# A change to a kernel

A Trainium2 kernel in Tile for eight cores. Each change is traced through the code before it is run; then its result is given, and at the end why.

## The inputs

From the reference program:

~~~python
kernel_name = 'mk_xattn_ffn_d1_seqx_r4_c7e211'
~~~

The reference program's inputs, by name, type and shape, before any split over the cores:

~~~text
x: bfloat16 [4, 512, 1024]
ctx_4096: bfloat16 [4, 64, 1024]
L0_xattn_Wq: bfloat16 [1536, 1024]
L0_xattn_Wk: bfloat16 [384, 1024]
L0_xattn_Wv: bfloat16 [384, 1024]
L0_xattn_Wo: bfloat16 [1024, 1536]
L0_ffn_w_gate: bfloat16 [2752, 1024]
L0_ffn_w_up: bfloat16 [2752, 1024]
L0_ffn_w_down: bfloat16 [1024, 2752]
~~~

## The kernel

This version passes the check below.

~~~python
from contextlib import ExitStack
from concourse import mybir, bass
from concourse.masks import make_identity
from concourse.libnrt import PhysicalAddress, get_dma_mask_from_physical, logical_to_physical_core_id
BF = mybir.dt.bfloat16
F32 = mybir.dt.float32
I8 = mybir.dt.int8
ALU = mybir.AluOpType
AF = mybir.ActivationFunctionType
X = mybir.AxisListType.X
POOL = mybir.EngineType.Pool
SCALE = 96.0 ** -0.5
GROUPS = [list(range(8))]
def input_shard_spec():
    eight = ("core_a", "core_b", "hbm")
    return {
        "x": (("core_a", "core_b"), None, None),
        "ctx_4096": (("core_a", "core_b"), None, None),
        "L0_xattn_Wq": ("hbm", None),
        "L0_xattn_Wk": ("hbm", None),
        "L0_xattn_Wv": ("hbm", None),
        "L0_xattn_Wo": (eight, None),
        "L0_ffn_w_gate": (eight, None),
        "L0_ffn_w_up": (eight, None),
        "L0_ffn_w_down": (eight, None),
    }
def kernel(tc, ins, outs):
    nc = tc.nc
    out = outs[0]
    x, ctx = ins["x"], ins["ctx_4096"]
    Wq, Wk, Wv, Wo = (ins["L0_xattn_" + n] for n in ("Wq", "Wk", "Wv", "Wo"))
    Wg, Wu, Wd = (ins["L0_ffn_w_" + n] for n in ("gate", "up", "down"))
    V, S, G, T = nc.vector, nc.scalar, nc.gpsimd, nc.tensor
    es = ExitStack()
    P0 = es.enter_context(tc.sbuf_pool(name="p0", bufs=1))
    idt = P0.tile([128, 128], BF, name="idt")
    make_identity(nc, idt[:])
    half = P0.tile([128, 1], F32, name="half")
    G.memset(half[:], -0.5)
    gu_all = P0.tile([128, 2, 8, 8, 344], BF, name="gu_all")
    x1 = [P0.tile([128, 1024], F32, name="x1_%d" % c) for c in range(2)]
    xqT = [P0.tile([128, 8, 128], BF, name="xqT%d" % c) for c in range(2)]
    sx = [P0.tile([128, 1], F32, name="sx%d" % c) for c in range(2)]
    wsend = [P0.tile([128, 2752], BF, name="ws%d" % i) for i in range(2)]
    dsend = P0.tile([128, 22, 128], BF, name="dsend")
    def layernorm(pool, src, dst):
        st = pool.tile([128, 12], F32, name="bnst", bufs=3)
        mv = pool.tile([128, 4], F32, name="bnmv", bufs=3)
        V.bn_stats(st[:, 0:6], src[:, 0:512])
        V.bn_stats(st[:, 6:12], src[:, 512:1024])
        V.bn_aggr(mv[:, 0:2], st[:])
        V.tensor_scalar(mv[:, 2:3], mv[:, 1:2], 1e-5, None, ALU.add)
        G.tensor_tensor(mv[:, 3:4], mv[:, 2:3], half[:], ALU.pow)
        V.tensor_scalar(dst, src, mv[:, 0:1], mv[:, 3:4], ALU.subtract, ALU.mult)
    def absmax_scale(pool, am, s):
        n = s.shape[0]
        inv = pool.tile([128, 1], F32, name="inv", bufs=4)
        V.tensor_scalar(s, am, 1.0 / 127.0, 1e-8, ALU.mult, ALU.max)
        V.reciprocal(inv[0:n, :], s)
        return inv[0:n, :]
    def copy(eng, dst, src):
        if eng == "s":
            S.copy(dst, src)
        else:
            V.tensor_copy(dst, src)
    ae = ExitStack()
    A = ae.enter_context(tc.sbuf_pool(name="att", bufs=1))
    wo_all = A.tile([128, 8, 12, 128], BF, name="wo_all")
    aorecv = [A.tile([128, 12, 128], BF, name="aorecv%d" % c) for c in range(2)]
    wosend = A.tile([128, 12, 128], BF, name="wosend")
    qT = A.tile([128, 8, 512], BF, name="qT")
    kT = A.tile([128, 2, 576], BF, name="kT")
    v = A.tile([128, 4, 2, 97], BF, name="v")
    vc = A.tile([128, 2, 2, 97], BF, name="vc")
    xo = A.tile([128, 2, 1024], BF, name="xo")
    ee = ExitStack()
    E = ee.enter_context(tc.sbuf_pool(name="early", bufs=1, side="right"))
    PE1 = ee.enter_context(tc.psum_pool(name="ps1", bufs=1))
    pid = nc.sync.partition_id()
    G.memset(v[:, :, :, 96:97], 1.0)
    G.memset(vc[:], 0.0)
    G.memset(vc[0:64, 0, :, 96:97], 1.0)
    G.memset(vc[64:128, 1, :, 96:97], 1.0)
    G.memset(dsend[:, 21, :], 0.0)
    def nat(*parts):
        a = E.tile([128, 1024], BF, name="nat", bufs=8)
        for (r0, n, w, src) in parts:
            nc.sync.dma_start(out=a[r0:r0 + n, 0:w], in_=src)
        return a
    def bank():
        return PE1.tile([128, 512], F32, name="bk", bufs=8)
    def transpose_blocks(mk, src, rows, dst, ncol=8, evict="s"):
        t = mk()[:].bitcast(BF).rearrange("p (k r) -> p k r", k=8)
        for k in range(ncol):
            T.transpose(t[:, k, 0:rows], src[0:rows, k * 128:(k + 1) * 128], idt[0:rows, 0:rows])
        copy(evict, dst, t[:, 0:ncol, 0:rows])
    xnT = E.tile([128, 8, 640], BF, name="xnT")
    wkT = E.tile([128, 8, 192], BF, name="wkT")
    wvT = E.tile([128, 8, 192], BF, name="wvT")
    def xtile(t):
        a = nat((0, 128, 1024, x[0, t * 128:(t + 1) * 128, :]))
        layernorm(E, a, a[:])
        transpose_blocks(bank, a, 128, xnT[:, :, t * 128:(t + 1) * 128], evict="vs"[t % 2])
    def load_kv(W, wT):
        for g in range(2):
            a = nat((0, 96, 1024, W[g * 96:(g + 1) * 96, :]))
            transpose_blocks(bank, a, 96, wT[:, :, g * 96:(g + 1) * 96])
    xtile(0)
    xtile(1)
    cx = nat((0, 64, 1024, ctx[0]), (64, 64, 1024, ctx[0]))
    transpose_blocks(bank, cx, 128, xnT[:, :, 512:640])
    xtile(2)
    load_kv(Wk, wkT)
    xtile(3)
    psc = bank()
    for g in range(2):
        ps = bank()
        lt = [wkT[:, k, g * 96:g * 96 + 96] for k in range(8)]
        for k in range(8):
            T.matmul(ps[0:96, :], lhsT=lt[k], rhs=xnT[:, k, 0:512], start=k == 0, stop=k == 7)
        for k in range(8):
            T.matmul(psc[0:96, g * 64:g * 64 + 64], lhsT=lt[k], rhs=xnT[:, k, 512:576], start=k == 0, stop=k == 7)
        V.tensor_copy(kT[0:96, g, 0:512], ps[0:96, :])
    V.tensor_copy(kT[0:96, :, 512:576], psc[0:96, 0:128].rearrange("p (g n) -> p g n", g=2))
    load_kv(Wv, wvT)
    def q_chunk(g, j):
        r0 = (4 * g + 3) * 96 + 32 * j
        a = nat((0, 96, 1024, Wq[(4 * g + j) * 96:(4 * g + j + 1) * 96, :]), (96, 32, 1024, Wq[r0:r0 + 32, :]))
        wT = E.tile([128, 8, 128], BF, name="wT", bufs=2)
        transpose_blocks(bank, a, 128, wT[:])
        ps = bank()
        for k in range(8):
            T.matmul(ps[:], lhsT=wT[:, k, :], rhs=xnT[:, k, 0:512], start=k == 0, stop=k == 7)
        S.activation(qT[0:96, 4 * g + j, :], ps[0:96, :], AF.Copy, scale=SCALE)
        V.tensor_scalar(qT[32 * j:32 * j + 32, 4 * g + 3, :], ps[96:128, :], SCALE, None, ALU.mult)
    def scales(a, rows, widths):
        am = E.tile([128, 4], F32, name="wam", bufs=4)
        for i, (t, w) in enumerate(zip(a, widths)):
            V.tensor_reduce(out=am[0:rows, i:i + 1], in_=t[0:rows, 0:w], axis=X, op=ALU.max, apply_absolute_value=True)
        if len(a) > 1:
            V.tensor_reduce(out=am[0:rows, 3:4], in_=am[0:rows, 0:len(a)], axis=X, op=ALU.max)
        m = am[0:rows, 3:4] if len(a) > 1 else am[0:rows, 0:1]
        s = am[0:rows, 3:4]
        return s, absmax_scale(E, m, s)
    def requant(a, rows, n, s, inv):
        i8 = E.tile([128, 1024], I8, name="wi8", bufs=1)
        S.activation(i8[0:rows, 0:n], a[0:rows, 0:n], AF.Copy, scale=inv)
        dq = E.tile([128, 1024], BF, name="wdq", bufs=2)
        V.tensor_scalar(dq[0:rows, 0:n], i8[0:rows, 0:n], s, None, ALU.mult)
        return dq
    cc_cm = tc.collective(
        replica_groups=GROUPS,
        shared_outs=[wo_all[:], gu_all[:, 0], gu_all[:, 1], aorecv[0][:], aorecv[1][:]], sems=5)
    cc = cc_cm.__enter__()
    def prep_wo():
        w0 = nat((0, 128, 1024, Wo[:, 0:1024]))
        w1 = nat((0, 128, 512, Wo[:, 1024:1536]))
        transpose_blocks(bank, w0, 128, wosend[:, 0:8, :], evict="v")
        transpose_blocks(bank, w1, 128, wosend[:, 8:12, :], ncol=4)
        i_wo = cc.remote_dma_broadcast_einops(
            wo_all[:].rearrange("p r k o -> p r (k o)"), wosend[:].rearrange("p k o -> p (k o)"),
            remote_sem=cc.sems[0], repeat="R p f -> S p R f")
        cc.wait_inc(cc.sems[0], i_wo, acquire=[wo_all[:]])
    def prep_gu(wi, W, t):
        snd = wsend[wi][:].rearrange("p (k r) -> p k r", k=8)
        rows = 128 if t < 2 else 88
        a = nat((0, rows, 1024, W[t * 128:t * 128 + rows, :]))
        s, inv = scales([a], rows, [1024])
        dq = requant(a, rows, 1024, s, inv)
        transpose_blocks(bank, dq, rows, snd[:, :, t * 128:t * 128 + rows], evict="sv"[t % 2])
        if t == 2:
            inc = cc.remote_dma_broadcast_einops(
                gu_all[:, wi].rearrange("p r k o -> p r (k o)"), wsend[wi][:],
                remote_sem=cc.sems[1 + wi], repeat="R p f -> S p R f")
            cc.wait_inc(cc.sems[1 + wi], inc, acquire=[gu_all[:, wi]])
    for t in range(5):
        ps = bank()
        for k in range(8):
            T.matmul(ps[:, 0:192], lhsT=xnT[:, k, t * 128:(t + 1) * 128], rhs=wvT[:, k, :], start=k == 0, stop=k == 7)
        pv = ps[:, 0:192].rearrange("p (g d) -> p g d", g=2)
        if t < 4:
            S.copy(v[:, t, :, 0:96], pv)
        else:
            S.copy(vc[0:64, 0, :, 0:96], pv[0:64])
            S.copy(vc[64:128, 1, :, 0:96], pv[64:128])
    for j in range(3):
        q_chunk(0, j)
        prep_gu(0, Wg, j)
    for j in range(3):
        q_chunk(1, j)
        prep_gu(1, Wu, j)
    prep_wo()
    for c in range(2):
        nc.sync.dma_start(out=xo[:, c, :], in_=x[0, bass.ds((pid % 2) * 128 + c * 256, 128), :])
    dn = [nat((0, 128, w, Wd[:, c0:c0 + w])) for (c0, w) in ((0, 1024), (1024, 1024), (2048, 704))]
    s, inv = scales(dn, 128, (1024, 1024, 704))
    for i, w in enumerate((1024, 1024, 704)):
        dq = requant(dn[i], 128, w, s, inv)
        t = bank()[:].bitcast(BF).rearrange("p (k r) -> p k r", k=8)
        nb = w // 128
        for k in range(nb):
            T.transpose(t[:, k, :], dq[:, k * 128:(k + 1) * 128], idt[:])
        copy("sv"[i % 2], dsend[:, 8 * i:8 * i + nb, :], t[:, 0:nb, :])
        if i == 2:
            T.transpose(t[0:64, nb, :], dq[:, 640:704], idt[:])
            S.copy(dsend[0:64, 21, :], t[0:64, nb, :])
    ee.close()
    le = ExitStack()
    L = le.enter_context(tc.sbuf_pool(name="late", bufs=1, side="right", reuse_waits="tile"))
    PS = le.enter_context(tc.psum_pool(name="ps2", bufs=1, reuse_waits="tile"))
    aosend = [L.tile([128, 2, 6, 128], BF, name="aosend%d" % c) for c in range(2)]
    pairs = [(q, g, hp) for q in range(4) for g in range(2) for hp in range(2)]
    sc, at, atT, pvt, osb = {}, {}, {}, {}, {}
    def scores(i):
        q, g, hp = pairs[i]
        ps = sc[i] = PS.tile([128, 1536], F32, name="sc", bufs=2)
        nm = L.tile([128, 2], F32, name="nm", bufs=4)
        a = at[i] = L.tile([128, 1152], BF, name="at", bufs=3)
        lt = [qT[0:96, 4 * g + 2 * hp + e, q * 128:(q + 1) * 128] for e in range(2)]
        T.matmul(ps[:, 0:512], lhsT=lt[0], rhs=kT[0:96, g, 0:512], start=True, stop=True)
        T.matmul(ps[:, 512:576], lhsT=lt[0], rhs=kT[0:96, g, 512:576], start=True, stop=True)
        T.matmul(ps[:, 960:1024], lhsT=lt[1], rhs=kT[0:96, g, 512:576], start=True, stop=True)
        T.matmul(ps[:, 1024:1536], lhsT=lt[1], rhs=kT[0:96, g, 0:512], start=True, stop=True)
        for e in range(2):
            win = ps[:, 0:576] if e == 0 else ps[:, 960:1536]
            V.tensor_reduce(out=nm[:, e:e + 1], in_=win, axis=X, op=ALU.max, negate=True)
            S.activation(a[:, e * 576:(e + 1) * 576], win, AF.Exp, bias=nm[:, e:e + 1])
    def trans(i, gi=None):
        a = at[i] if i < n else None
        spare = sc[min(i, n - 1)][:].bitcast(BF)
        cx = spare[:, 1152:1280]
        ob = spare[:, 1280:1664]
        if a:
            mm = PS.tile([128, 8, 128], BF, name="mm", bufs=1)
            o = atT[i] = L.tile([128, 9, 128], BF, name="atT", bufs=2)
            T.transpose(cx, a[:, 512:640], idt[:])
            for b in range(8):
                T.transpose(mm[:, b, :], a[:, (b + b // 4) * 128:(b + b // 4 + 1) * 128], idt[:])
        if gi is not None:
            for j in range(3):
                T.transpose(ob[:, j * 128:(j + 1) * 128], osb[gi][:, j * 128:(j + 1) * 128], idt[:])
        if a:
            V.tensor_copy(o[:, 0:5, :], mm[:, 0:5, :])
            S.copy(o[:, 5:8, :], mm[:, 5:8, :])
            S.copy(o[:, 8, :], cx)
        if gi is not None:
            q, g, _ = pairs[2 * gi]
            S.copy(aosend[q // 2][:, q % 2, 3 * g:3 * g + 3, :], ob.rearrange("p (j t) -> p j t", j=3))
    def pvs(i):
        q, g, hp = pairs[i]
        if hp == 0:
            pvt[i // 2] = PS.tile([128, 512], F32, name="pv", bufs=1)
        p = pvt[i // 2]
        for e in range(2):
            o = p[:, (2 * hp + e) * 97:(2 * hp + e + 1) * 97]
            for b in range(4):
                T.matmul(o, lhsT=atT[i][:, 4 * e + b, :], rhs=v[:, b, g, :], start=b == 0, stop=False)
            T.matmul(o, lhsT=atT[i][:, 8, :], rhs=vc[:, e, g, :], start=False, stop=True)
        if hp == 1:
            o4 = p[:, 0:388].rearrange("p (h d) -> p h d", h=4)
            rc = L.tile([128, 4, 1], F32, name="rc", bufs=2)
            V.reciprocal(rc[:], o4[:, :, 96:97])
            ob = osb[i // 2] = L.tile([128, 384], BF, name="osb", bufs=2)
            V.tensor_tensor(ob[:].rearrange("p (h d) -> p h d", h=4), o4[:, :, 0:96], rc[:].to_broadcast([128, 4, 96]), ALU.mult)
    def exchange(c):
        for arm in tc.SwitchCoreId([POOL], n=256):
            r = arm.logical % 8
            h = r % 2
            for tgt, par in ((r ^ 1, 1 - h), (r, h)):
                phys = logical_to_physical_core_id(arm.logical - r + tgt, arm.node_id_4, trn_type="TRN2")
                pa = PhysicalAddress.from_phys(phys, node_id=arm.node_id_4)
                cc.remote_dma(aorecv[c][:, 6 * h:6 * h + 6, :], aosend[c][:, par], remote_sem=cc.sems[3 + c],
                              pid=pa.pnc, routing_id=pa.rid,
                              dma_engine_mask=get_dma_mask_from_physical(arm.pa.phys, phys))
        cc.wait_inc(cc.sems[3 + c], 32, acquire=[aorecv[c][:]])
    def wo_proj(c):
        ps = PS.tile([128, 1536], F32, name="sc", bufs=2)
        for hf in range(2):
            hs = slice(hf * 512, (hf + 1) * 512)
            for kk in range(12):
                T.matmul(ps[:, hs], lhsT=aorecv[c][:, kk, :], rhs=wo_all[:, 4 * hf:4 * hf + 4, kk, :],
                         start=kk == 0, stop=kk == 11)
            V.tensor_tensor(x1[c][:, hs], ps[:, hs], xo[:, c, hs], ALU.add)
    xq = {}
    def ln2(c):
        xc = L.tile([128, 1024], F32, name="xc", bufs=1)
        layernorm(L, x1[c], xc[:])
        am = L.tile([128, 1], F32, name="xam", bufs=2)
        V.tensor_reduce(out=am[:], in_=xc[:], axis=X, op=ALU.max, apply_absolute_value=True)
        inv = absmax_scale(L, am[:], sx[c][:])
        i8 = L.tile([128, 1024], I8, name="xi8", bufs=1)
        S.activation(i8[:], xc[:], AF.Copy, scale=inv)
        xq[c] = L.tile([128, 1024], BF, name="xq", bufs=2)
        V.tensor_copy(xq[c][:], i8[:])
    def xq_trans(c):
        mk = lambda: PS.tile([128, 512], F32, name="mm", bufs=1)
        transpose_blocks(mk, xq[c], 128, xqT[c][:], evict="v")
    n = len(pairs)
    with tc.manual_schedule(engines={mybir.EngineType.PE}):
        scores(0)
        for i in range(n + 2):
            if i + 1 < n:
                scores(i + 1)
            gi = (i - 3) // 2 if i >= 3 and i % 2 == 1 else None
            trans(i, gi)
            if gi is not None and gi % 4 == 3:
                exchange(gi // 4)
            if 1 <= i <= n:
                pvs(i - 1)
        wo_proj(0)
        ln2(0)
        wo_proj(1)
        ln2(1)
        xq_trans(0)
        xq_trans(1)
    cc_cm.__exit__(None, None, None)
    le.close()
    ae.close()
    F = es.enter_context(tc.sbuf_pool(name="ffn", bufs=1, reuse_waits="tile"))
    PF = es.enter_context(tc.psum_pool(name="ps3", bufs=1, reuse_waits="tile"))
    down_all = F.tile([128, 8, 22, 128], BF, name="down_all")
    with tc.collective(replica_groups=GROUPS, shared_outs=[down_all[:]], sems=1) as c2:
        inc = c2.remote_dma_broadcast_einops(
            down_all[:].rearrange("p r k o -> p r (k o)"), dsend[:].rearrange("p k o -> p (k o)"),
            remote_sem=c2.sems[0], repeat="R p f -> S p R f")
        c2.wait_inc(c2.sems[0], inc, acquire=[down_all[:]])
    hq = {}
    def gate_up(c):
        h = F.tile([128, 2752], F32, name="h", bufs=2)
        hm = F.tile([128, 8], F32, name="hm", bufs=2)
        for R in range(8):
            ps = PF.tile([128, 1024], F32, name="gu", bufs=3)
            for wi in range(2):
                for k in range(8):
                    T.matmul(ps[:, wi * 512:wi * 512 + 344], lhsT=xqT[c][:, k, :], rhs=gu_all[:, wi, R, k, :],
                             start=k == 0, stop=k == 7)
            sil = F.tile([128, 344], F32, name="sil", bufs=2)
            S.activation(sil[:], ps[:, 0:344], AF.Silu, scale=sx[c][:])
            hs = h[:, R * 344:(R + 1) * 344]
            V.scalar_tensor_tensor(hs, ps[:, 512:856], sx[c][:], sil[:], ALU.mult, ALU.mult)
            V.tensor_reduce(out=hm[:, R:R + 1], in_=hs, axis=X, op=ALU.max, apply_absolute_value=True)
        am = F.tile([128, 1], F32, name="ham", bufs=2)
        sh = F.tile([128, 1], F32, name="sh", bufs=2)
        V.tensor_reduce(out=am[:], in_=hm[:], axis=X, op=ALU.max)
        inv = absmax_scale(F, am[:], sh[:])
        q = F.tile([128, 2816], BF, name="hq", bufs=1)
        G.memset(q[:, 2752:2816], 0.0)
        for (c0, w) in ((0, 1024), (1024, 1024), (2048, 704)):
            i8 = F.tile([128, 1024], I8, name="hi8", bufs=2)
            S.activation(i8[:, 0:w], h[:, c0:c0 + w], AF.Copy, scale=inv)
            V.tensor_copy(q[:, c0:c0 + w], i8[:, 0:w])
        hq[c] = (q, sh)
    def down(c, w, done):
        q, sh = hq[c]
        hqT = F.tile([128, 22, 128], BF, name="hqT", bufs=2)
        mk = lambda: PF.tile([128, 512], F32, name="mm", bufs=2)
        for i, (c0, nb) in enumerate(((0, 8), (8, 8), (16, 6))):
            transpose_blocks(mk, q[:, c0 * 128:(c0 + nb) * 128], 128, hqT[:, c0:c0 + nb, :], ncol=nb, evict="vsv"[i])
        y = F.tile([128, 1024], BF, name="y", bufs=2)
        for p in range(1024 // w):
            hs = slice(p * w, (p + 1) * w)
            ps = PF.tile([128, 512], F32, name="gu", bufs=3)
            for k in range(22):
                T.matmul(ps[:, 0:w], lhsT=hqT[:, k, :], rhs=down_all[:, p * w // 128:(p + 1) * w // 128, k, :],
                         start=k == 0, stop=k == 21)
            V.scalar_tensor_tensor(y[:, hs], ps[:, 0:w], sh[:], x1[c][:, hs], ALU.mult, ALU.add)
            done(y, hs)
    gate_up(0)
    gate_up(1)
    fin = gu_all[:].rearrange("p a r k o -> p (a r k o)")[:, 0:16384].rearrange("p (c r d) -> p c r d", c=2, r=8)
    with tc.collective(replica_groups=GROUPS, shared_outs=[fin], sems=6) as c3:
        def send(c, sem):
            def f(y, hs):
                sm = sem.pop(0)
                for arm in tc.SwitchCoreId([POOL], n=256):
                    r = arm.logical % 8
                    phys = logical_to_physical_core_id(arm.logical - r, arm.node_id_4, trn_type="TRN2")
                    pa = PhysicalAddress.from_phys(phys, node_id=arm.node_id_4)
                    full = get_dma_mask_from_physical(arm.pa.phys, phys)
                    bits = [e for e in range(16) if full >> e & 1][:8]
                    c3.remote_dma(fin[:, c, r, hs], y[:, hs], remote_sem=sm, pid=pa.pnc, routing_id=pa.rid,
                                  dma_engine_mask=sum(1 << e for e in bits))
                    if r == 0:
                        c3.wait_inc(sm, 64, acquire=[fin[:, c, :, hs]])
                for r in range(8):
                    t0 = (2 * c + r % 2) * 128
                    [nc.sync, nc.scalar][r % 2].dma_start(out=out[r // 2, t0:t0 + 128, hs], in_=fin[:, c, r, hs])
            return f
        down(0, 512, send(0, list(c3.sems[0:2])))
        down(1, 256, send(1, list(c3.sems[2:6])))
    es.close()
~~~

## The check

Each version is built for the chip and then run in the instruction-level simulator with its race detector on. The run must end, and the outputs must be finite and agree with the reference within bounds. A version can fail by a data race, a semaphore race, a deadlock, NaN or inf, wrong values, a read of memory that it has not written, or a refusal by the build. The simulator fills memory that was never written with NaN and refuses most reads of bytes that still belong to an earlier tile. Tile gives a tile its slot at its first write; tiles of one tag take their slots in the order in which the code first writes them, while other ready work may be reordered; a deadlock over slots is found when the kernel is built.

## Change 1, to the kernel above

~~~diff
--- before.py
+++ after.py
@@ -37,7 +37,7 @@
     make_identity(nc, idt[:])
     half = P0.tile([128, 1], F32, name="half")
     G.memset(half[:], -0.5)
-    gu_all = P0.tile([128, 2, 8, 8, 344], BF, name="gu_all")
+    gu_all = [P0.tile([128, 8, 8, 344], BF, name="gu_all%d" % i) for i in range(2)]
     x1 = [P0.tile([128, 1024], F32, name="x1_%d" % c) for c in range(2)]
     xqT = [P0.tile([128, 8, 128], BF, name="xqT%d" % c) for c in range(2)]
     sx = [P0.tile([128, 1], F32, name="sx%d" % c) for c in range(2)]
@@ -66,7 +66,7 @@
     ae = ExitStack()
     A = ae.enter_context(tc.sbuf_pool(name="att", bufs=1))
     wo_all = A.tile([128, 8, 12, 128], BF, name="wo_all")
-    aorecv = [A.tile([128, 12, 128], BF, name="aorecv%d" % c) for c in range(2)]
+    aorecv = [A.tile([128, 1536], BF, name="aorecv%d" % c) for c in range(2)]
     wosend = A.tile([128, 12, 128], BF, name="wosend")
     qT = A.tile([128, 8, 512], BF, name="qT")
     kT = A.tile([128, 2, 576], BF, name="kT")
@@ -82,8 +82,10 @@
     G.memset(vc[0:64, 0, :, 96:97], 1.0)
     G.memset(vc[64:128, 1, :, 96:97], 1.0)
     G.memset(dsend[:, 21, :], 0.0)
-    def nat(*parts):
-        a = E.tile([128, 1024], BF, name="nat", bufs=8)
+    scratch = gu_all[1][:].rearrange("p r k o -> p (r k o)")
+    def slot(i):
+        return scratch[:, i * 1024:(i + 1) * 1024]
+    def load(a, *parts):
         for (r0, n, w, src) in parts:
             nc.sync.dma_start(out=a[r0:r0 + n, 0:w], in_=src)
         return a
@@ -97,21 +99,35 @@
     xnT = E.tile([128, 8, 640], BF, name="xnT")
     wkT = E.tile([128, 8, 192], BF, name="wkT")
     wvT = E.tile([128, 8, 192], BF, name="wvT")
+    xt = [load(slot(t), (0, 128, 1024, x[0, t * 128:(t + 1) * 128, :])) for t in range(2)]
+    cx = load(slot(4), (0, 64, 1024, ctx[0]), (64, 64, 1024, ctx[0]))
+    xt += [load(slot(t), (0, 128, 1024, x[0, t * 128:(t + 1) * 128, :])) for t in range(2, 4)]
+    wkv = [load(slot(5 + 2 * i + g), (0, 96, 1024, W[g * 96:(g + 1) * 96, :])) for i, W in enumerate((Wk, Wv)) for g in range(2)]
+    wq = []
+    for i in range(6):
+        g, j = i // 3, i % 3
+        r0 = (4 * g + 3) * 96 + 32 * j
+        wq.append(load(slot(9 + i), (0, 96, 1024, Wq[(4 * g + j) * 96:(4 * g + j + 1) * 96, :]), (96, 32, 1024, Wq[r0:r0 + 32, :])))
+    wo_nat = load(E.tile([128, 1536], BF, name="wo_nat"), (0, 128, 1536, Wo[:, :]))
+    gu_nat = [[load(E.tile([128, 1024], BF, name="gun%d%d" % (wi, t)), (0, 128 if t < 2 else 88, 1024, W[t * 128:min(344, t * 128 + 128), :]))
+               for t in range(3)] for wi, W in enumerate((Wg, Wu))]
+    dn_nat = load(E.tile([128, 2752], BF, name="dn"), (0, 128, 2752, Wd[:, :]))
+    for c in range(2):
+        nc.sync.dma_start(out=xo[:, c, :], in_=x[0, bass.ds((pid % 2) * 128 + c * 256, 128), :])
     def xtile(t):
-        a = nat((0, 128, 1024, x[0, t * 128:(t + 1) * 128, :]))
-        layernorm(E, a, a[:])
+        a = xt[t]
+        layernorm(E, a, a)
         transpose_blocks(bank, a, 128, xnT[:, :, t * 128:(t + 1) * 128], evict="vs"[t % 2])
-    def load_kv(W, wT):
+    def prep_kv(i, wT):
         for g in range(2):
-            a = nat((0, 96, 1024, W[g * 96:(g + 1) * 96, :]))
-            transpose_blocks(bank, a, 96, wT[:, :, g * 96:(g + 1) * 96])
+            transpose_blocks(bank, wkv[2 * i + g], 96, wT[:, :, g * 96:(g + 1) * 96])
     xtile(0)
     xtile(1)
-    cx = nat((0, 64, 1024, ctx[0]), (64, 64, 1024, ctx[0]))
     transpose_blocks(bank, cx, 128, xnT[:, :, 512:640])
     xtile(2)
-    load_kv(Wk, wkT)
     xtile(3)
+    prep_kv(0, wkT)
+    prep_kv(1, wvT)
     psc = bank()
     for g in range(2):
         ps = bank()
@@ -122,12 +138,9 @@
             T.matmul(psc[0:96, g * 64:g * 64 + 64], lhsT=lt[k], rhs=xnT[:, k, 512:576], start=k == 0, stop=k == 7)
         V.tensor_copy(kT[0:96, g, 0:512], ps[0:96, :])
     V.tensor_copy(kT[0:96, :, 512:576], psc[0:96, 0:128].rearrange("p (g n) -> p g n", g=2))
-    load_kv(Wv, wvT)
     def q_chunk(g, j):
-        r0 = (4 * g + 3) * 96 + 32 * j
-        a = nat((0, 96, 1024, Wq[(4 * g + j) * 96:(4 * g + j + 1) * 96, :]), (96, 32, 1024, Wq[r0:r0 + 32, :]))
-        wT = E.tile([128, 8, 128], BF, name="wT", bufs=2)
-        transpose_blocks(bank, a, 128, wT[:])
+        wT = slot(15 + 3 * g + j).rearrange("p (k r) -> p k r", k=8)
+        transpose_blocks(bank, wq[3 * g + j], 128, wT)
         ps = bank()
         for k in range(8):
             T.matmul(ps[:], lhsT=wT[:, k, :], rhs=xnT[:, k, 0:512], start=k == 0, stop=k == 7)
@@ -148,15 +161,9 @@
         dq = E.tile([128, 1024], BF, name="wdq", bufs=2)
         V.tensor_scalar(dq[0:rows, 0:n], i8[0:rows, 0:n], s, None, ALU.mult)
         return dq
-    cc_cm = tc.collective(
-        replica_groups=GROUPS,
-        shared_outs=[wo_all[:], gu_all[:, 0], gu_all[:, 1], aorecv[0][:], aorecv[1][:]], sems=5)
-    cc = cc_cm.__enter__()
     def prep_wo():
-        w0 = nat((0, 128, 1024, Wo[:, 0:1024]))
-        w1 = nat((0, 128, 512, Wo[:, 1024:1536]))
-        transpose_blocks(bank, w0, 128, wosend[:, 0:8, :], evict="v")
-        transpose_blocks(bank, w1, 128, wosend[:, 8:12, :], ncol=4)
+        transpose_blocks(bank, wo_nat[:, 0:1024], 128, wosend[:, 0:8, :], evict="v")
+        transpose_blocks(bank, wo_nat[:, 1024:1536], 128, wosend[:, 8:12, :], ncol=4)
         i_wo = cc.remote_dma_broadcast_einops(
             wo_all[:].rearrange("p r k o -> p r (k o)"), wosend[:].rearrange("p k o -> p (k o)"),
             remote_sem=cc.sems[0], repeat="R p f -> S p R f")
@@ -164,15 +171,15 @@
     def prep_gu(wi, W, t):
         snd = wsend[wi][:].rearrange("p (k r) -> p k r", k=8)
         rows = 128 if t < 2 else 88
-        a = nat((0, rows, 1024, W[t * 128:t * 128 + rows, :]))
+        a = gu_nat[wi][t]
         s, inv = scales([a], rows, [1024])
         dq = requant(a, rows, 1024, s, inv)
         transpose_blocks(bank, dq, rows, snd[:, :, t * 128:t * 128 + rows], evict="sv"[t % 2])
         if t == 2:
             inc = cc.remote_dma_broadcast_einops(
-                gu_all[:, wi].rearrange("p r k o -> p r (k o)"), wsend[wi][:],
+                gu_all[wi][:].rearrange("p r k o -> p r (k o)"), wsend[wi][:],
                 remote_sem=cc.sems[1 + wi], repeat="R p f -> S p R f")
-            cc.wait_inc(cc.sems[1 + wi], inc, acquire=[gu_all[:, wi]])
+            cc.wait_inc(cc.sems[1 + wi], inc, acquire=[gu_all[wi][:]])
     for t in range(5):
         ps = bank()
         for k in range(8):
@@ -183,16 +190,17 @@
         else:
             S.copy(vc[0:64, 0, :, 0:96], pv[0:64])
             S.copy(vc[64:128, 1, :, 0:96], pv[64:128])
-    for j in range(3):
-        q_chunk(0, j)
-        prep_gu(0, Wg, j)
-    for j in range(3):
-        q_chunk(1, j)
-        prep_gu(1, Wu, j)
+    for i in range(6):
+        q_chunk(i // 3, i % 3)
+    cc_cm = tc.collective(
+        replica_groups=GROUPS,
+        shared_outs=[wo_all[:], gu_all[0][:], gu_all[1][:], aorecv[0][:], aorecv[1][:]], sems=5)
+    cc = cc_cm.__enter__()
     prep_wo()
-    for c in range(2):
-        nc.sync.dma_start(out=xo[:, c, :], in_=x[0, bass.ds((pid % 2) * 128 + c * 256, 128), :])
-    dn = [nat((0, 128, w, Wd[:, c0:c0 + w])) for (c0, w) in ((0, 1024), (1024, 1024), (2048, 704))]
+    for wi, W in enumerate((Wg, Wu)):
+        for t in range(3):
+            prep_gu(wi, W, t)
+    dn = [dn_nat[:, c0:c0 + w] for (c0, w) in ((0, 1024), (1024, 1024), (2048, 704))]
     s, inv = scales(dn, 128, (1024, 1024, 704))
     for i, w in enumerate((1024, 1024, 704)):
         dq = requant(dn[i], 128, w, s, inv)
@@ -208,9 +216,11 @@
     le = ExitStack()
     L = le.enter_context(tc.sbuf_pool(name="late", bufs=1, side="right", reuse_waits="tile"))
     PS = le.enter_context(tc.psum_pool(name="ps2", bufs=1, reuse_waits="tile"))
-    aosend = [L.tile([128, 2, 6, 128], BF, name="aosend%d" % c) for c in range(2)]
+    aosend = [L.tile([128, 768], BF, name="aosend%d" % q) for q in range(4)]
     pairs = [(q, g, hp) for q in range(4) for g in range(2) for hp in range(2)]
-    sc, at, atT, pvt, osb = {}, {}, {}, {}, {}
+    sc, at, atT, mp = {}, {}, {}, {}
+    def mp_tile():
+        return PS.tile([128, 512], F32, name="mp", bufs=2)
     def scores(i):
         q, g, hp = pairs[i]
         ps = sc[i] = PS.tile([128, 1536], F32, name="sc", bufs=2)
@@ -225,43 +235,34 @@
             win = ps[:, 0:576] if e == 0 else ps[:, 960:1536]
             V.tensor_reduce(out=nm[:, e:e + 1], in_=win, axis=X, op=ALU.max, negate=True)
             S.activation(a[:, e * 576:(e + 1) * 576], win, AF.Exp, bias=nm[:, e:e + 1])
-    def trans(i, gi=None):
-        a = at[i] if i < n else None
-        spare = sc[min(i, n - 1)][:].bitcast(BF)
-        cx = spare[:, 1152:1280]
-        ob = spare[:, 1280:1664]
-        if a:
-            mm = PS.tile([128, 8, 128], BF, name="mm", bufs=1)
-            o = atT[i] = L.tile([128, 9, 128], BF, name="atT", bufs=2)
-            T.transpose(cx, a[:, 512:640], idt[:])
-            for b in range(8):
-                T.transpose(mm[:, b, :], a[:, (b + b // 4) * 128:(b + b // 4 + 1) * 128], idt[:])
-        if gi is not None:
-            for j in range(3):
-                T.transpose(ob[:, j * 128:(j + 1) * 128], osb[gi][:, j * 128:(j + 1) * 128], idt[:])
-        if a:
-            V.tensor_copy(o[:, 0:5, :], mm[:, 0:5, :])
-            S.copy(o[:, 5:8, :], mm[:, 5:8, :])
-            S.copy(o[:, 8, :], cx)
-        if gi is not None:
-            q, g, _ = pairs[2 * gi]
-            S.copy(aosend[q // 2][:, q % 2, 3 * g:3 * g + 3, :], ob.rearrange("p (j t) -> p j t", j=3))
+    def trans(i):
+        a = at[i]
+        mp[i] = mp_tile()
+        m0 = mp[i][:].bitcast(BF)[:, 0:512].rearrange("p (b t) -> p b t", b=4)
+        m1 = sc[i][:].bitcast(BF)[:, 2048:2688].rearrange("p (b t) -> p b t", b=5)
+        o = atT[i] = L.tile([128, 9, 128], BF, name="atT", bufs=2)
+        for b in range(9):
+            T.transpose(m0[:, b, :] if b < 4 else m1[:, b - 4, :], a[:, b * 128:(b + 1) * 128], idt[:])
+        S.copy(o[:, 0:4, :], m0)
+        V.tensor_copy(o[:, 4:9, :], m1)
     def pvs(i):
         q, g, hp = pairs[i]
-        if hp == 0:
-            pvt[i // 2] = PS.tile([128, 512], F32, name="pv", bufs=1)
-        p = pvt[i // 2]
+        p = mp[i][:, 256:450]
         for e in range(2):
-            o = p[:, (2 * hp + e) * 97:(2 * hp + e + 1) * 97]
+            o = p[:, e * 97:(e + 1) * 97]
             for b in range(4):
-                T.matmul(o, lhsT=atT[i][:, 4 * e + b, :], rhs=v[:, b, g, :], start=b == 0, stop=False)
-            T.matmul(o, lhsT=atT[i][:, 8, :], rhs=vc[:, e, g, :], start=False, stop=True)
-        if hp == 1:
-            o4 = p[:, 0:388].rearrange("p (h d) -> p h d", h=4)
-            rc = L.tile([128, 4, 1], F32, name="rc", bufs=2)
-            V.reciprocal(rc[:], o4[:, :, 96:97])
-            ob = osb[i // 2] = L.tile([128, 384], BF, name="osb", bufs=2)
-            V.tensor_tensor(ob[:].rearrange("p (h d) -> p h d", h=4), o4[:, :, 0:96], rc[:].to_broadcast([128, 4, 96]), ALU.mult)
+                T.matmul(o, lhsT=atT[i][:, 5 * e + b, :], rhs=v[:, b, g, :], start=b == 0, stop=False)
+            T.matmul(o, lhsT=atT[i][:, 4, :], rhs=vc[:, e, g, :], start=False, stop=True)
+        o2 = p.rearrange("p (h d) -> p h d", h=2)
+        rc = L.tile([128, 2, 1], F32, name="rc", bufs=2)
+        V.reciprocal(rc[:], o2[:, :, 96:97])
+        hd = (4 * g + 2 * hp) * 96
+        if i % 2:
+            for e in range(2):
+                S.activation(aosend[q][:, hd + e * 96:hd + e * 96 + 96], o2[:, e, 0:96], AF.Copy, scale=rc[:, e, :])
+        else:
+            V.tensor_tensor(aosend[q][:, hd:hd + 192].rearrange("p (h d) -> p h d", h=2), o2[:, :, 0:96],
+                            rc[:].to_broadcast([128, 2, 96]), ALU.mult)
     def exchange(c):
         for arm in tc.SwitchCoreId([POOL], n=256):
             r = arm.logical % 8
@@ -269,21 +270,24 @@
             for tgt, par in ((r ^ 1, 1 - h), (r, h)):
                 phys = logical_to_physical_core_id(arm.logical - r + tgt, arm.node_id_4, trn_type="TRN2")
                 pa = PhysicalAddress.from_phys(phys, node_id=arm.node_id_4)
-                cc.remote_dma(aorecv[c][:, 6 * h:6 * h + 6, :], aosend[c][:, par], remote_sem=cc.sems[3 + c],
+                cc.remote_dma(aorecv[c][:, 768 * h:768 * h + 768], aosend[2 * c + par][:], remote_sem=cc.sems[3 + c],
                               pid=pa.pnc, routing_id=pa.rid,
                               dma_engine_mask=get_dma_mask_from_physical(arm.pa.phys, phys))
         cc.wait_inc(cc.sems[3 + c], 32, acquire=[aorecv[c][:]])
     def wo_proj(c):
+        aoT = L.tile([128, 12, 128], BF, name="aoT", bufs=2)
+        transpose_blocks(mp_tile, aorecv[c][:, 0:1024], 128, aoT[:, 0:8, :], evict="v")
+        transpose_blocks(mp_tile, aorecv[c][:, 1024:1536], 128, aoT[:, 8:12, :], ncol=4)
         ps = PS.tile([128, 1536], F32, name="sc", bufs=2)
         for hf in range(2):
             hs = slice(hf * 512, (hf + 1) * 512)
             for kk in range(12):
-                T.matmul(ps[:, hs], lhsT=aorecv[c][:, kk, :], rhs=wo_all[:, 4 * hf:4 * hf + 4, kk, :],
+                T.matmul(ps[:, hs], lhsT=aoT[:, kk, :], rhs=wo_all[:, 4 * hf:4 * hf + 4, kk, :],
                          start=kk == 0, stop=kk == 11)
             V.tensor_tensor(x1[c][:, hs], ps[:, hs], xo[:, c, hs], ALU.add)
     xq = {}
     def ln2(c):
-        xc = L.tile([128, 1024], F32, name="xc", bufs=1)
+        xc = L.tile([128, 1024], F32, name="xc", bufs=2)
         layernorm(L, x1[c], xc[:])
         am = L.tile([128, 1], F32, name="xam", bufs=2)
         V.tensor_reduce(out=am[:], in_=xc[:], axis=X, op=ALU.max, apply_absolute_value=True)
@@ -293,20 +297,20 @@
         xq[c] = L.tile([128, 1024], BF, name="xq", bufs=2)
         V.tensor_copy(xq[c][:], i8[:])
     def xq_trans(c):
-        mk = lambda: PS.tile([128, 512], F32, name="mm", bufs=1)
-        transpose_blocks(mk, xq[c], 128, xqT[c][:], evict="v")
+        transpose_blocks(mp_tile, xq[c], 128, xqT[c][:], evict="v")
     n = len(pairs)
     with tc.manual_schedule(engines={mybir.EngineType.PE}):
         scores(0)
-        for i in range(n + 2):
-            if i + 1 < n:
-                scores(i + 1)
-            gi = (i - 3) // 2 if i >= 3 and i % 2 == 1 else None
-            trans(i, gi)
-            if gi is not None and gi % 4 == 3:
-                exchange(gi // 4)
-            if 1 <= i <= n:
+        scores(1)
+        for i in range(n + 1):
+            if i < n:
+                trans(i)
+            if i > 0:
                 pvs(i - 1)
+                if i % 8 == 0:
+                    exchange(i // 8 - 1)
+            if i + 2 < n:
+                scores(i + 2)
         wo_proj(0)
         ln2(0)
         wo_proj(1)
@@ -332,7 +336,7 @@
             ps = PF.tile([128, 1024], F32, name="gu", bufs=3)
             for wi in range(2):
                 for k in range(8):
-                    T.matmul(ps[:, wi * 512:wi * 512 + 344], lhsT=xqT[c][:, k, :], rhs=gu_all[:, wi, R, k, :],
+                    T.matmul(ps[:, wi * 512:wi * 512 + 344], lhsT=xqT[c][:, k, :], rhs=gu_all[wi][:, R, k, :],
                              start=k == 0, stop=k == 7)
             sil = F.tile([128, 344], F32, name="sil", bufs=2)
             S.activation(sil[:], ps[:, 0:344], AF.Silu, scale=sx[c][:])
@@ -367,7 +371,7 @@
             done(y, hs)
     gate_up(0)
     gate_up(1)
-    fin = gu_all[:].rearrange("p a r k o -> p (a r k o)")[:, 0:16384].rearrange("p (c r d) -> p c r d", c=2, r=8)
+    fin = gu_all[0][:].rearrange("p r k o -> p (r k o)")[:, 0:16384].rearrange("p (c r d) -> p c r d", c=2, r=8)
     with tc.collective(replica_groups=GROUPS, shared_outs=[fin], sems=6) as c3:
         def send(c, sem):
             def f(y, hs):
~~~

### Trace

1. The hunks, in order.
- `gu_all` becomes two tiles `[128, 8, 8, 344]`.
- `aorecv` becomes `[128, 1536]`.
- `nat` (8 slots) and `wT` (2 slots) go. `slot(i)`, a view of 1024 columns of `gu_all[1]`, and `load` replace them. `wo_nat`, six `gun..` tiles and `dn` are new in `early`.
- All loads, `xo` included, are issued up front, and `prep_kv` for both K and V precedes the K matmuls.
- `tc.collective(...)` is entered after all six `q_chunk` calls. `prep_wo` then comes before the `prep_gu` calls.
- `aosend` becomes four `[128, 768]` tiles. Tag `mp` (2 banks) replaces `mm` and `pv`.
- `trans`, `pvs`, `exchange`, `wo_proj` and the loop are rewritten. `xc` gets 2 slots and `fin` views `gu_all[0]`.

2. Scratch bounds. One `gu_all[1]` row holds 8·8·344 = 22016 elements. The slots in use are x 0–3, ctx 4, K/V 5–8 (`5 + 2 * i + g`), Wq 9–14 and the transposed Wq 15–20 (`15 + 3 * g + j`). The top is 21·1024 = 21504. No index repeats, so no load overwrites a live slot.

3. Who writes the scratch before each read? x and Wq slots are filled on 128 rows (Wq as 96 + 32), ctx as 64 + 64. K/V slots hold 96 rows, and `transpose_blocks(bank, wkv[...], 96, ...)` reads `src[0:96]`. The third gate/up tile holds 344 − 256 = 88 rows, and `rows` is 88 there. `dn_nat` and `wo_nat` are full. Nothing unwritten is read.

4. Can a peer's broadcast land in `gu_all[1]` while this core still reads `slot(20)`? The broadcast into `gu_all[wi]` is issued inside `cc`, which names `gu_all[1][:]` in `shared_outs` and is entered after the six `q_chunk` calls. The last scratch reads are traced before that entry, so the declared buffer has earlier accessors for the entry to follow. The printed code has a second instance of this handover: `fin` lies over `gu_all` bytes that `gate_up(1)` reads, and only the `c3` entry separates them. The lowering of the entry is not printed; the textual order and the declaration are both right.

5. SBUF space is close to the limit, so bytes per partition, with small tiles rounded to 32.
- `p0`: 256 + 32 + 88064 + 8192 + 4096 + 64 + 11008 + 5632 = 117344.
- `att`: 24576 + 6144 + 3072 + 8192 + 2304 + 1568 + 800 + 4096 = 50752.
- `early`: 10240 + 3072 + 3072 + 3072 + 12288 + 5504 + 1024 + 4096 + 544 (small tiles) = 42912.
- Total 211008. The Trainium skill's SBUF page gives 224 KiB less 16 KiB of descriptor scratch, about 208 KiB. That leaves about 1,800.

The old `early` was 42528, so growth is 384 bytes. `late` is near 38 KB, smaller than `early`. The `ffn` pool is unchanged and `gu_all` keeps its total bytes. It fits.

6. PSUM space: `sc` is 3 banks × 2, `mp` is 1 × 2, together 8 of 8.

7. Layout of `at`. For e = 0 columns 0:576 are 512 x-keys then 64 ctx keys. For e = 1 the window `ps[:, 960:1536]` puts 64 ctx keys at 576:640 and x-keys at 640:1152. Blocks 0–3 are head 0, block 4 is both ctx parts and blocks 5–8 are head 1. `atT[i][:, 5 * e + b, :]` reads 0–3 and 5–8; index 4 meets `vc[:, e, g, :]`, which is zero in the other head's 64 rows. The values match.

8. PSUM placement in `trans`. `m0` is bf16 0:512, fp32 columns 0:256 of `mp[i]`. `m1` is bf16 2048:2688, fp32 1024:1344, inside the third bank of `sc[i]`. Those columns held scores, but each transpose reads `at[i]`, whose Exp has read the scores already, and the max reduction feeds Exp's bias. Output dtype equals input dtype, and all runs are even and aligned.

9. Does `start=True` in `pvs` damage `m0`, in the same bank? The Trainium skill's PSUM page says a first matmul clears bits over the bank, not data. The matmuls also read `atT[i]`, which `S.copy(o[:, 0:4, :], m0)` fills first. Head 0's group ends with `stop=True` before head 1's begins, at columns 256:353 and 353:450. No transpose enters that bank between them: `trans(i+1)` has the other `mp` slot. The accumulation stays whole.

10. Slots on the fixed PE order.
- First trips: scores 0 and 1; i = 0 does trans 0, then scores 2 into `sc` slot 0, whose last reader copies `m1` of trans 0. i = 1 does trans 1, pvs 0, scores 3; `at[3]` takes `at[0]`'s slot, read by trans 0.
- i = 2: trans 2 takes `mp` slot 0 and `atT` slot 0, both last used by pvs 0 and its normalisation.
- i = 8: trans 8, pvs 7, `exchange(0)`, scores 10.
- i = 16: only pvs 15 and `exchange(1)`.

`wo_proj(0)` then takes the `mp` slots of 14 and 15. Every awaited release lies earlier in PE order, so no cycle forms.

11. Normalisation. `o2[:, :, 96:97]` gives two denominators. Odd i uses ScalarE with a `[128, 1]` scale; even i uses VectorE with one PSUM input and `rc` in SBUF. Outputs are bf16 in SBUF, so operands are legal. `hd = (4g + 2hp)·96` runs over 0, 192, 384, 576, covering all 768 columns.

12. Exchange. After pvs 7, `aosend[0]` and `aosend[1]` are complete; after pvs 15 the other two are. Target parity `par` receives `aosend[2 * c + par]`, agreeing with `xo` at `(pid % 2) * 128 + c * 256`. Each core receives two halves at 768·h, 16 increments each, against a wait for 32. `wo_proj` transposes 8 + 4 blocks into `aoT`; block kk is features 128·kk, matching `wo_all`. All 12 blocks are written before the matmuls.

13. Remaining: `fin` needs 16384 of 22016 elements and lies on the same first half as before. Broadcast semaphores 0, 1 and 2 keep their pairing though their order changes.

14. No fault was found. The riskiest access is the peers' write into `gu_all[1]` over live scratch, closed by entering `tc.collective` with `gu_all[1][:]` in `shared_outs` after the `q_chunk` loop; the space margin of about 1,800 bytes is second. The forecast is that the version passes.

Verdict before the run: it passes the check (chance of passing: 84 in 100).

### Result

The version passed the check.

## Why change 1 passed

A near version failed with a data race:

~~~text
concourse.bass_interp.WorkerRaceCondition: Worker process crashed during simulation: 1 (exit code 1), 2 (exit code 1), 3 (exit code 1), 4 (exit code 1), 5 (exit code 1), 6 (exit code 1), 8 (exit code 1)
Worker 1 raised bass_rust.RaceCondition: Multi-core race on gu_all1_105: prior op issued by core 0, current op issued by core 6 (detected on core 0)
WRITE(gu_all1_105) without proper synchronization with prior op READ(gu_all1_105) which is core 0 PE instruction #339, but this WRITE is only synchronized with core 0 PE instructions through #144.
[cut]
~~~

From that version to this one:

~~~diff
--- before.py
+++ after.py
@@ -162,8 +162,4 @@
         V.tensor_scalar(dq[0:rows, 0:n], i8[0:rows, 0:n], s, None, ALU.mult)
         return dq
-    cc_cm = tc.collective(
-        replica_groups=GROUPS,
-        shared_outs=[wo_all[:], gu_all[0][:], gu_all[1][:], aorecv[0][:], aorecv[1][:]], sems=5)
-    cc = cc_cm.__enter__()
     def prep_wo():
         transpose_blocks(bank, wo_nat[:, 0:1024], 128, wosend[:, 0:8, :], evict="v")
@@ -197,4 +193,8 @@
     for i in range(6):
         q_chunk(i // 3, i % 3)
+    cc_cm = tc.collective(
+        replica_groups=GROUPS,
+        shared_outs=[wo_all[:], gu_all[0][:], gu_all[1][:], aorecv[0][:], aorecv[1][:]], sems=5)
+    cc = cc_cm.__enter__()
     prep_wo()
     for wi, W in enumerate((Wg, Wu)):
~~~

The new risk is that `gu_all[1]` has two uses. It is first this core's scratch: `scratch = gu_all[1][:].rearrange(...)` holds the loaded x, ctx, Wk, Wv and Wq and, through `wT = slot(15 + 3 * g + j)...`, the transposed Wq chunks. Later it receives every peer's Wu broadcast. A peer pushes when its own `prep_gu` is ready, and no data dependency on this core's side holds that peer back.

The line that keeps it right is `cc_cm = tc.collective(...)` with `gu_all[1][:]` in `shared_outs`, placed after the loop `q_chunk(i // 3, i % 3)`. Every scratch read is traced before it.

The near version differs only in that entry's place: it stood before `def prep_wo():`, ahead of all six `q_chunk` calls. Its message reports a write to `gu_all1_105` issued by core 6 against a read by core 0 PE #339, the write being ordered with core 0's PE only through #144. The pair is likely a peer's Wu broadcast and a `q_chunk` transpose or matmul, the PE work on scratch that follows the early entry.

The rule, taken from the message and this difference, is that the entry orders peers' writes behind accesses traced before it, not behind later ones. The kernel before the change could enter early, because its `nat` and `wT` tiles were private to the core.

The trace in hindsight. The forecast was right. Step 4 decided it: it asked whether a peer's broadcast could land while `slot(20)` is still read, and closed that with the entry's place after the `q_chunk` calls and with `gu_all[1][:]` in `shared_outs`.

Recounted: 21·1024 = 21504 of 22016 columns, and 117344 + 50752 + 42912 = 211008 bytes, about 1,800 under the limit of about 208 KiB.

Step 4 rested on the lowering of the entry, which is not printed. The near run now shows that the entry's position sets how far the ordering reaches. The pass also settles the small space margin of step 5 for the build. A run of this version on a chip: not run.

To carry over. When a buffer named in a collective's `shared_outs` is also used as local scratch and only the entry separates the two uses, check that every access to it as scratch is traced before the collective is entered; the entry does not order accesses after it before peers' writes.
